# A change to a kernel

A Trainium2 kernel in Tile for eight cores. Each change is traced through the code before it is run; then its result is given, and at the end why.

## The inputs

From the reference program:

~~~python
kernel_name = 'mk_xattn_seq_d1_seqx_r4_9772ff'
~~~

The reference program's inputs, by name, type and shape, before any split over the cores:

~~~text
x: bfloat16 [16, 256, 256]
ctx_768: bfloat16 [16, 256, 192]
L0_xattn_ln1_g: bfloat16 [256]
L0_xattn_ln1_b: bfloat16 [256]
L0_xattn_ln2_g: bfloat16 [256]
L0_xattn_ln2_b: bfloat16 [256]
L0_xattn_ln3_g: bfloat16 [256]
L0_xattn_ln3_b: bfloat16 [256]
L0_xattn_sa_wq: bfloat16 [256, 1024]
L0_xattn_sa_wk: bfloat16 [256, 1024]
L0_xattn_sa_wv: bfloat16 [256, 1024]
L0_xattn_sa_wo: bfloat16 [1024, 256]
L0_xattn_sa_bo: bfloat16 [256]
L0_xattn_ca_wq: bfloat16 [256, 1024]
L0_xattn_ca_wk: bfloat16 [192, 1024]
L0_xattn_ca_wv: bfloat16 [192, 1024]
L0_xattn_ca_wo: bfloat16 [1024, 256]
L0_xattn_ca_bo: bfloat16 [256]
L0_xattn_ff_w1: bfloat16 [256, 2048]
L0_xattn_ff_b1: bfloat16 [2048]
L0_xattn_ff_w2: bfloat16 [1024, 256]
L0_xattn_ff_b2: bfloat16 [256]
~~~

## The kernel

This version passes the check below.

~~~python
from concourse import mybir
import concourse.bass as bass
from concourse.masks import make_identity
BF = mybir.dt.bfloat16
F32 = mybir.dt.float32
ALU = mybir.AluOpType
ACT = mybir.ActivationFunctionType
CORES = ("core_a", "core_b", "hbm")
P = 128
NB = 2
H = 16
EPS = 1e-5
def input_shard_spec():
    return {"x": (CORES, None, None), "ctx_768": (CORES, None, None)}
def kernel(tc, ins, outs):
    nc = tc.nc
    out = outs[0]
    g = lambda n: ins["L0_xattn_" + n]
    with (
        tc.sbuf_pool(name="const", bufs=1) as cst,
        tc.sbuf_pool(name="work", bufs=2) as wk,
        tc.psum_pool(name="psS", bufs=2) as psS,
        tc.psum_pool(name="psO", bufs=2) as psO,
        tc.psum_pool(name="psP", bufs=2) as psP,
    ):
        x = ins["x"]
        xt = []
        for b in range(NB):
            t = cst.tile([P, 2, 256], BF, name=f"x{b}")
            nc.sync.dma_start(out=t[:], in_=x[b].rearrange("(p j) d -> p j d", j=2))
            xt.append(t)
        vecs = cst.tile([28, 128], BF, name="vecs")
        r = 0
        for n in ("ln1_g", "ln1_b", "ln2_g", "ln2_b", "ln3_g", "ln3_b"):
            nc.scalar.dma_start(out=vecs[r : r + 2, :], in_=g(n)[:].rearrange("(c p) -> c p", p=128))
            r += 2
        nc.scalar.dma_start(out=vecs[12:28, :], in_=g("ff_b1")[:].rearrange("(c p) -> c p", p=128))
        def loadw(name, k, c, n):
            t = cst.tile([k, c, n], BF, name=name)
            nc.sync.dma_start(out=t[:], in_=g(name)[:, :].rearrange("(c k) n -> k c n", k=k))
            return t
        sa_wq = loadw("sa_wq", 128, 2, 1024)
        sa_wk = loadw("sa_wk", 128, 2, 1024)
        sa_wv = loadw("sa_wv", 128, 2, 1024)
        ct = []
        for b in range(NB):
            t = cst.tile([P, 2, 192], BF, name=f"c{b}")
            nc.sync.dma_start(out=t[:], in_=ins["ctx_768"][b].rearrange("(p j) d -> p j d", j=2))
            ct.append(t)
        ca_wk = loadw("ca_wk", 96, 2, 1024)
        ca_wv = loadw("ca_wv", 96, 2, 1024)
        sa_wo = loadw("sa_wo", 128, 8, 256)
        ca_wq = loadw("ca_wq", 128, 2, 1024)
        ca_wo = loadw("ca_wo", 128, 8, 256)
        ff_w1 = loadw("ff_w1", 128, 2, 2048)
        ff_w2 = loadw("ff_w2", 128, 8, 256)
        bias = {}
        for n in ("sa_bo", "ca_bo", "ff_b2"):
            t = cst.tile([P, 256], BF, name=n)
            nc.gpsimd.dma_start(out=t[:], in_=g(n)[:].unsqueeze(0).broadcast_to([P, 256]))
            bias[n] = t
        ident = cst.tile([P, P], BF, name="ident")
        make_identity(nc, ident[:])
        mhalf = cst.tile([P, 2], F32, name="mhalf")
        nc.gpsimd.memset(mhalf[:], -0.5)
        pv = psP.tile([P, 28], BF, name="pv", tag="pp")
        nc.tensor.transpose(pv[:], vecs[:], ident[:28, :28])
        vc = cst.tile([P, 28], F32, name="vc")
        nc.vector.tensor_copy(vc[:], pv[:])
        lng = lambda i, c: vc[:, 4 * i + c : 4 * i + c + 1]
        lnb = lambda i, c: vc[:, 4 * i + 2 + c : 4 * i + 3 + c]
        def layernorm_T(i, xin):
            st = wk.tile([P, 2, 6], F32, name="st")
            mv = wk.tile([P, 2, 2], F32, name="mv")
            for j in range(2):
                nc.vector.bn_stats(st[:, j, :], xin[:, j, :])
                nc.vector.bn_aggr(mv[:, j, :], st[:, j, :])
            ve = wk.tile([P, 2], F32, name="ve")
            nc.gpsimd.tensor_scalar(ve[:], mv[:, :, 1], EPS, None, ALU.add)
            rs = wk.tile([P, 2], F32, name="rs")
            nc.gpsimd.tensor_tensor(rs[:], ve[:], mhalf[:], ALU.pow)
            z = wk.tile([P, 2, 256], BF, name="z")
            pt = psP.tile([P, 2, 256], BF, name="pt", tag="pp")
            for j in range(2):
                nc.vector.tensor_scalar(z[:, j, :], xin[:, j, :], mv[:, j, 0:1], rs[:, j : j + 1], ALU.subtract, ALU.mult)
                for c in range(2):
                    nc.tensor.transpose(pt[:, c, j * 128 : (j + 1) * 128], z[:, j, c * 128 : (c + 1) * 128], ident[:])
            hT = wk.tile([P, 2, 256], BF, name="hT")
            for c in range(2):
                nc.vector.tensor_scalar(hT[:, c, :], pt[:, c, :], lng(i, c), lnb(i, c), ALU.mult, ALU.add)
            return hT
        evi = [0]
        def evac(o, i):
            evi[0] += 1
            if evi[0] % 3 == 0:
                nc.scalar.copy(o, i)
            else:
                nc.vector.tensor_copy(o, i)
        def projT(w, hT, name):
            o = wk.tile([P, 8, 256], BF, name=name)
            for m2 in range(4):
                ps = psP.tile([P, 2, 256], F32, name="ps", tag="pp")
                for mm in range(2):
                    m = m2 * 2 + mm
                    for c in range(2):
                        nc.tensor.matmul(ps[:, mm, :], w[:, c, m * 128 : (m + 1) * 128], hT[:, c, :], start=c == 0, stop=c == 1)
                evac(o[:, m2 * 2 : m2 * 2 + 2, :], ps[:])
            return o
        def projV(w, hT, name):
            o = wk.tile([P, 2, H, 65], BF, name=name)
            nc.gpsimd.memset(o[:, :, :, 64:65], 1.0)
            for kt in range(2):
                for hf in range(2):
                    ps = psP.tile([P, 8, 64], F32, name="ps", tag="pp")
                    for c in range(2):
                        nc.tensor.matmul(ps[:], hT[:, c, kt * 128 : (kt + 1) * 128], w[:, c, hf * 512 : (hf + 1) * 512], start=c == 0, stop=c == 1)
                    evac(o[:, kt, hf * 8 : (hf + 1) * 8, 0:64], ps[:])
            return o
        def attention(qT, kT, v):
            oT = wk.tile([P, 8, 256], BF, name="oT")
            for hp in range(8):
                s = psS.tile([P, 2, 2, 256], F32, name="s")
                for kt in range(2):
                    for j in range(2):
                        r = slice(64 * j, 64 * j + 64)
                        nc.tensor.matmul(s[:, j, kt, :], kT[r, hp, kt * 128 : (kt + 1) * 128], qT[r, hp, :], start=True, stop=True)
                p = wk.tile([P, 2, 2, 256], BF, name="p", bufs=3)
                nc.scalar.activation(p[:], s[:], ACT.Exp, scale=0.125)
                o = psO.tile([P, 2, 2, 65], F32, name="o")
                for qt in range(2):
                    for j in range(2):
                        for kt in range(2):
                            nc.tensor.matmul(o[:, qt, j, :], p[:, j, kt, qt * 128 : (qt + 1) * 128], v[:, kt, 2 * hp + j, :], start=kt == 0, stop=kt == 1)
                rec = wk.tile([P, 2, 2, 1], F32, name="rec")
                nc.vector.reciprocal(rec[:], o[:, :, :, 64:65])
                on = wk.tile([P, 2, 2, 64], BF, name="on", bufs=3)
                nc.vector.tensor_tensor(on[:], o[:, :, :, 0:64], rec[:].broadcast_to([P, 2, 2, 64]), ALU.mult)
                pt = psP.tile([P, 2, 128], BF, name="pt2", tag="pp")
                for qt in range(2):
                    nc.tensor.transpose(pt[:, qt, :], on[:, qt].rearrange("p a b -> p (a b)"), ident[:])
                nc.vector.tensor_copy(oT[:, hp, :], pt[:].rearrange("p a b -> p (a b)"))
            return oT
        def outproj(oT, w, res, name):
            ps = psP.tile([P, 2, 256], F32, name="ps", tag="pp")
            for qt in range(2):
                for c in range(8):
                    nc.tensor.matmul(ps[:, qt, :], oT[:, c, qt * 128 : (qt + 1) * 128], w[:, c, :], start=c == 0, stop=c == 7)
            o = wk.tile([P, 2, 256], F32, name=name)
            nc.vector.tensor_tensor(o[:], ps[:], res[:], ALU.add)
            return o
        def addbias(xin, b, name):
            o = wk.tile([P, 2, 256], F32, name=name)
            nc.gpsimd.tensor_tensor(o[:], xin[:], b[:].unsqueeze(1).broadcast_to([P, 2, 256]), ALU.add)
            return o
        def transpose_ctx(b):
            cT = wk.tile([96, 2, 256], BF, name="cT")
            pt = psP.tile([96, 2, 256], BF, name="pt", tag="pp")
            for j in range(2):
                for c in range(2):
                    nc.tensor.transpose(pt[:, c, j * 128 : (j + 1) * 128], ct[b][:, j, c * 96 : (c + 1) * 96], ident[:])
            nc.vector.tensor_copy(cT[:], pt[:])
            return cT
        fin = cst.tile([P, 4, 256], BF, name="fin")
        hT = [layernorm_T(0, xt[b]) for b in range(NB)]
        xb = [addbias(xt[b], bias["sa_bo"], "xb") for b in range(NB)]
        q = [None] * 2
        k = [None] * 2
        v = [None] * 2
        k2 = [None] * 2
        v2 = [None] * 2
        x1 = [None] * 2
        for b in range(NB):
            q[b] = projT(sa_wq, hT[b], "q")
            k[b] = projT(sa_wk, hT[b], "k")
            v[b] = projV(sa_wv, hT[b], "v")
        for b in range(NB):
            oT = attention(q[b], k[b], v[b])
            cT = transpose_ctx(b)
            k2[b] = projT(ca_wk, cT, "k2")
            v2[b] = projV(ca_wv, cT, "v2")
            x1[b] = outproj(oT, sa_wo, xb[b], "x1")
        for b in range(NB):
            h2 = layernorm_T(1, x1[b])
            xb1 = addbias(x1[b], bias["ca_bo"], "xb")
            q2 = projT(ca_wq, h2, "q")
            oT = attention(q2, k2[b], v2[b])
            x2 = outproj(oT, ca_wo, xb1, "x2")
            h3 = layernorm_T(2, x2)
            xb2 = addbias(x2, bias["ff_b2"], "xb")
            u = wk.tile([P, 8, 256], BF, name="u")
            for m in range(8):
                ps = psP.tile([P, 2, 256], F32, name="ps", tag="pp")
                for t in range(2):
                    mm = m + 8 * t
                    for c in range(2):
                        nc.tensor.matmul(ps[:, t, :], ff_w1[:, c, mm * 128 : (mm + 1) * 128], h3[:, c, :], start=c == 0, stop=c == 1)
                ge = wk.tile([P, 256], BF, name="ge")
                nc.scalar.activation(ge[:], ps[:, 1, :], ACT.Gelu, bias=vc[:, 20 + m : 21 + m])
                nc.vector.scalar_tensor_tensor(u[:, m, :], ps[:, 0, :], vc[:, 12 + m : 13 + m], ge[:], ALU.add, ALU.mult)
            ps = psP.tile([P, 2, 256], F32, name="ps", tag="pp")
            for qt in range(2):
                for c in range(8):
                    nc.tensor.matmul(ps[:, qt, :], u[:, c, qt * 128 : (qt + 1) * 128], ff_w2[:, c, :], start=c == 0, stop=c == 7)
            nc.vector.tensor_tensor(fin[:, 2 * b : 2 * b + 2, :], ps[:], xb2[:], ALU.add)
        every = cst.tile([P, 8, 1024], BF, name="every")
        with tc.collective(replica_groups=[list(range(8))], shared_outs=[every[:]], sems=1) as cc:
            (recv,) = cc.sems
            inc = cc.remote_dma_broadcast_einops(every[:], fin[:].rearrange("p a b -> p (a b)"), remote_sem=recv, repeat="R p f -> S p R f")
            cc.wait_inc(recv, inc, acquire=[every[:]])
        for b in range(NB):
            nc.sync.dma_start(
                out=out[:, :, :].rearrange("(r b) (p j) d -> b p r (j d)", b=2, j=2)[b],
                in_=every[:, :, b * 512 : (b + 1) * 512],
            )
~~~

## The check

Each version is built for the chip and then run in the instruction-level simulator with its race detector on. The run must end, and the outputs must be finite and agree with the reference within bounds. A version can fail by a data race, a semaphore race, a deadlock, NaN or inf, wrong values, a read of memory that it has not written, or a refusal by the build. The simulator fills memory that was never written with NaN and refuses most reads of bytes that still belong to an earlier tile. Tile gives a tile its slot at its first write; tiles of one tag take their slots in the order in which the code first writes them, while other ready work may be reordered; a deadlock over slots is found when the kernel is built.

## Change 1, to the kernel above

~~~diff
--- before.py
+++ after.py
@@ -10,205 +10,325 @@
 NB = 2
 H = 16
 EPS = 1e-5
+NWARM = 10
 def input_shard_spec():
     return {"x": (CORES, None, None), "ctx_768": (CORES, None, None)}
 def kernel(tc, ins, outs):
     nc = tc.nc
-    out = outs[0]
-    g = lambda n: ins["L0_xattn_" + n]
     with (
         tc.sbuf_pool(name="const", bufs=1) as cst,
         tc.sbuf_pool(name="work", bufs=2) as wk,
         tc.psum_pool(name="psS", bufs=2) as psS,
-        tc.psum_pool(name="psO", bufs=2) as psO,
+        tc.psum_pool(name="psO", bufs=1) as psO,
         tc.psum_pool(name="psP", bufs=2) as psP,
+        tc.manual_schedule(engines={mybir.EngineType.PE}),
     ):
-        x = ins["x"]
-        xt = []
+        emit(tc, nc, ins, outs[0], cst, wk, psS, psO, psP)
+def emit(tc, nc, ins, out, cst, wk, psS, psO, psP):
+    g = lambda n: ins["L0_xattn_" + n]
+    x = ins["x"]
+    vec1 = cst.tile([4, 128], BF, name="vec1")
+    vec2 = cst.tile([24, 128], BF, name="vec2")
+    def loadv(t, r, n, k):
+        nc.scalar.dma_start(out=t[r : r + k, :], in_=g(n)[:].rearrange("(c p) -> c p", p=128))
+    xt = [cst.tile([P, 2, 256], BF, name=f"x{b}") for b in range(NB)]
+    ct = [cst.tile([P, 2, 192], BF, name=f"c{b}") for b in range(NB)]
+    def loadx(b):
+        nc.sync.dma_start(out=xt[b][:], in_=x[b].rearrange("(p j) d -> p j d", j=2))
+    def loadc(b):
+        nc.sync.dma_start(out=ct[b][:], in_=ins["ctx_768"][b].rearrange("(p j) d -> p j d", j=2))
+    def loadw(name, k, c, n):
+        t = cst.tile([k, c, n], BF, name=name)
+        nc.sync.dma_start(out=t[:], in_=g(name)[:, :].rearrange("(c k) n -> k c n", k=k))
+        return t
+    loadx(0)
+    loadv(vec1, 0, "ln1_g", 2)
+    loadv(vec1, 2, "ln1_b", 2)
+    sa_wq = loadw("sa_wq", 128, 2, 1024)
+    sa_wk = loadw("sa_wk", 128, 2, 1024)
+    sa_wv = loadw("sa_wv", 128, 2, 1024)
+    loadx(1)
+    for i, n in enumerate(("ln2_g", "ln2_b", "ln3_g", "ln3_b")):
+        loadv(vec2, 2 * i, n, 2)
+    loadv(vec2, 8, "ff_b1", 16)
+    sa_wo = loadw("sa_wo", 128, 8, 256)
+    loadc(0)
+    loadc(1)
+    ca_wk = loadw("ca_wk", 96, 2, 1024)
+    ca_wv = loadw("ca_wv", 96, 2, 1024)
+    ca_wq = loadw("ca_wq", 128, 2, 1024)
+    ca_wo = loadw("ca_wo", 128, 8, 256)
+    ff_w1 = loadw("ff_w1", 128, 2, 2048)
+    ff_w2 = loadw("ff_w2", 128, 8, 256)
+    ident = cst.tile([P, P], BF, name="ident")
+    make_identity(nc, ident[:])
+    mhalf = cst.tile([P, 2], F32, name="mhalf")
+    nc.gpsimd.memset(mhalf[:], -0.5)
+    bias = {}
+    for n in ("sa_bo", "ca_bo", "ff_b2"):
+        t = cst.tile([P, 256], BF, name=n)
+        nc.gpsimd.dma_start(out=t[:], in_=g(n)[:].unsqueeze(0).broadcast_to([P, 256]))
+        bias[n] = t
+    warm = cst.tile([P, 512], BF, name="warm")
+    nc.vector.memset(warm[:], 0.0)
+    for _ in range(NWARM):
+        pw = psP.tile([P, 512], F32, name="pw", tag="pp")
+        nc.tensor.matmul(pw[:], warm[:, :128], warm[:], start=True, stop=True)
+    def vec_cols(t, n, name):
+        pv = psP.tile([P, n], BF, name="pv", tag="pp")
+        nc.tensor.transpose(pv[:], t[:], ident[:n, :n])
+        c = cst.tile([P, n], F32, name=name)
+        nc.vector.tensor_copy(c[:], pv[:])
+        return c
+    vcs = {}
+    def lngb(i, c):
+        t, o = (vcs[1], 0) if i == 0 else (vcs[2], 4 * (i - 1))
+        return t[:, o + c : o + c + 1], t[:, o + 2 + c : o + 3 + c]
+    def ln_stats(i, b, xin):
+        st = wk.tile([P, 2, 6], F32, name="st")
+        mv = wk.tile([P, 2, 2], F32, name="mv")
+        ve = wk.tile([P, 2], F32, name="ve")
+        rs = wk.tile([P, 2], F32, name="rs")
+        z = wk.tile([P, 2, 256], BF, name="z")
+        for j in range(2):
+            nc.vector.bn_stats(st[:, j, :], xin[:, j, :])
+            nc.vector.bn_aggr(mv[:, j, :], st[:, j, :])
+        nc.gpsimd.tensor_scalar(ve[:], mv[:, :, 1], EPS, None, ALU.add)
+        nc.gpsimd.tensor_tensor(rs[:], ve[:], mhalf[:], ALU.pow)
+        for j in range(2):
+            nc.vector.tensor_scalar(z[:, j, :], xin[:, j, :], mv[:, j, 0:1], rs[:, j : j + 1], ALU.subtract, ALU.mult)
+        return z
+    def ln_T(i, b, z):
+        pt = psP.tile([P, 2, 256], BF, name="pt", tag="pp")
+        for j in range(2):
+            for c in range(2):
+                nc.tensor.transpose(pt[:, c, j * 128 : (j + 1) * 128], z[:, j, c * 128 : (c + 1) * 128], ident[:])
+        hT = cst.tile([P, 2, 256], BF, name=f"hT{i}{b}")
+        for c in range(2):
+            gc, bc = lngb(i, c)
+            nc.vector.tensor_scalar(hT[:, c, :], pt[:, c, :], gc, bc, ALU.mult, ALU.add)
+        return hT
+    evi = [0]
+    def evac(o, i):
+        evi[0] += 1
+        if evi[0] % 5 in (0, 2):
+            nc.vector.tensor_copy(o, i)
+        else:
+            nc.scalar.copy(o, i)
+    def unitT(w, hT, o, m2):
+        ps = psP.tile([P, 2, 256], F32, name="ps", tag="pp")
+        for mm in range(2):
+            m = m2 * 2 + mm
+            for c in range(2):
+                nc.tensor.matmul(ps[:, mm, :], w[:, c, m * 128 : (m + 1) * 128], hT[:, c, :], start=c == 0, stop=c == 1)
+        evac(o[:, m2 * 2 : m2 * 2 + 2, :], ps[:])
+    def unitV(w, hT, o, kt, hf):
+        ps = psP.tile([P, 8, 64], F32, name="ps", tag="pp")
+        for c in range(2):
+            nc.tensor.matmul(ps[:], hT[:, c, kt * 128 : (kt + 1) * 128], w[:, c, hf * 512 : (hf + 1) * 512], start=c == 0, stop=c == 1)
+        evac(o[:, kt, hf * 8 : (hf + 1) * 8, 0:64], ps[:])
+    def newv(name):
+        o = cst.tile([P, 2, H, 65], BF, name=name)
+        nc.gpsimd.memset(o[:, :, :, 64:65], 1.0)
+        return o
+    newq = lambda name: cst.tile([P, 8, 256], BF, name=name)
+    T = {}
+    for a in "sc":
         for b in range(NB):
-            t = cst.tile([P, 2, 256], BF, name=f"x{b}")
-            nc.sync.dma_start(out=t[:], in_=x[b].rearrange("(p j) d -> p j d", j=2))
-            xt.append(t)
-        vecs = cst.tile([28, 128], BF, name="vecs")
-        r = 0
-        for n in ("ln1_g", "ln1_b", "ln2_g", "ln2_b", "ln3_g", "ln3_b"):
-            nc.scalar.dma_start(out=vecs[r : r + 2, :], in_=g(n)[:].rearrange("(c p) -> c p", p=128))
-            r += 2
-        nc.scalar.dma_start(out=vecs[12:28, :], in_=g("ff_b1")[:].rearrange("(c p) -> c p", p=128))
-        def loadw(name, k, c, n):
-            t = cst.tile([k, c, n], BF, name=name)
-            nc.sync.dma_start(out=t[:], in_=g(name)[:, :].rearrange("(c k) n -> k c n", k=k))
-            return t
-        sa_wq = loadw("sa_wq", 128, 2, 1024)
-        sa_wk = loadw("sa_wk", 128, 2, 1024)
-        sa_wv = loadw("sa_wv", 128, 2, 1024)
-        ct = []
-        for b in range(NB):
-            t = cst.tile([P, 2, 192], BF, name=f"c{b}")
-            nc.sync.dma_start(out=t[:], in_=ins["ctx_768"][b].rearrange("(p j) d -> p j d", j=2))
-            ct.append(t)
-        ca_wk = loadw("ca_wk", 96, 2, 1024)
-        ca_wv = loadw("ca_wv", 96, 2, 1024)
-        sa_wo = loadw("sa_wo", 128, 8, 256)
-        ca_wq = loadw("ca_wq", 128, 2, 1024)
-        ca_wo = loadw("ca_wo", 128, 8, 256)
-        ff_w1 = loadw("ff_w1", 128, 2, 2048)
-        ff_w2 = loadw("ff_w2", 128, 8, 256)
-        bias = {}
-        for n in ("sa_bo", "ca_bo", "ff_b2"):
-            t = cst.tile([P, 256], BF, name=n)
-            nc.gpsimd.dma_start(out=t[:], in_=g(n)[:].unsqueeze(0).broadcast_to([P, 256]))
-            bias[n] = t
-        ident = cst.tile([P, P], BF, name="ident")
-        make_identity(nc, ident[:])
-        mhalf = cst.tile([P, 2], F32, name="mhalf")
-        nc.gpsimd.memset(mhalf[:], -0.5)
-        pv = psP.tile([P, 28], BF, name="pv", tag="pp")
-        nc.tensor.transpose(pv[:], vecs[:], ident[:28, :28])
-        vc = cst.tile([P, 28], F32, name="vc")
-        nc.vector.tensor_copy(vc[:], pv[:])
-        lng = lambda i, c: vc[:, 4 * i + c : 4 * i + c + 1]
-        lnb = lambda i, c: vc[:, 4 * i + 2 + c : 4 * i + 3 + c]
-        def layernorm_T(i, xin):
-            st = wk.tile([P, 2, 6], F32, name="st")
-            mv = wk.tile([P, 2, 2], F32, name="mv")
-            for j in range(2):
-                nc.vector.bn_stats(st[:, j, :], xin[:, j, :])
-                nc.vector.bn_aggr(mv[:, j, :], st[:, j, :])
-            ve = wk.tile([P, 2], F32, name="ve")
-            nc.gpsimd.tensor_scalar(ve[:], mv[:, :, 1], EPS, None, ALU.add)
-            rs = wk.tile([P, 2], F32, name="rs")
-            nc.gpsimd.tensor_tensor(rs[:], ve[:], mhalf[:], ALU.pow)
-            z = wk.tile([P, 2, 256], BF, name="z")
-            pt = psP.tile([P, 2, 256], BF, name="pt", tag="pp")
-            for j in range(2):
-                nc.vector.tensor_scalar(z[:, j, :], xin[:, j, :], mv[:, j, 0:1], rs[:, j : j + 1], ALU.subtract, ALU.mult)
-                for c in range(2):
-                    nc.tensor.transpose(pt[:, c, j * 128 : (j + 1) * 128], z[:, j, c * 128 : (c + 1) * 128], ident[:])
-            hT = wk.tile([P, 2, 256], BF, name="hT")
+            T["q", a, b] = newq(f"q{a}{b}")
+            T["k", a, b] = newq(f"k{a}{b}")
+            T["v", a, b] = newv(f"v{a}{b}")
+            T["oT", a, b] = newq(f"oT{a}{b}")
+    hT = {}
+    cT = {}
+    W = {("q", "s"): sa_wq, ("k", "s"): sa_wk, ("v", "s"): sa_wv, ("q", "c"): ca_wq, ("k", "c"): ca_wk, ("v", "c"): ca_wv}
+    def src(t, a, b):
+        if a == "s":
+            return hT[0, b]
+        return hT[1, b] if t == "q" else cT[b]
+    def QK(t, a, b, u):
+        return lambda: unitT(W[t, a], src(t, a, b), T[t, a, b], u)
+    def V(a, b, kt, hf):
+        return lambda: unitV(W["v", a], src("v", a, b), T["v", a, b], kt, hf)
+    def tr_ctx(b):
+        t = cst.tile([96, 2, 256], BF, name=f"cT{b}")
+        pt = psP.tile([96, 2, 256], BF, name="pt", tag="pp")
+        for j in range(2):
             for c in range(2):
-                nc.vector.tensor_scalar(hT[:, c, :], pt[:, c, :], lng(i, c), lnb(i, c), ALU.mult, ALU.add)
-            return hT
-        evi = [0]
-        def evac(o, i):
-            evi[0] += 1
-            if evi[0] % 3 == 0:
-                nc.scalar.copy(o, i)
-            else:
-                nc.vector.tensor_copy(o, i)
-        def projT(w, hT, name):
-            o = wk.tile([P, 8, 256], BF, name=name)
-            for m2 in range(4):
-                ps = psP.tile([P, 2, 256], F32, name="ps", tag="pp")
-                for mm in range(2):
-                    m = m2 * 2 + mm
-                    for c in range(2):
-                        nc.tensor.matmul(ps[:, mm, :], w[:, c, m * 128 : (m + 1) * 128], hT[:, c, :], start=c == 0, stop=c == 1)
-                evac(o[:, m2 * 2 : m2 * 2 + 2, :], ps[:])
-            return o
-        def projV(w, hT, name):
-            o = wk.tile([P, 2, H, 65], BF, name=name)
-            nc.gpsimd.memset(o[:, :, :, 64:65], 1.0)
+                nc.tensor.transpose(pt[:, c, j * 128 : (j + 1) * 128], ct[b][:, j, c * 96 : (c + 1) * 96], ident[:])
+        evac(t[:], pt[:])
+        cT[b] = t
+    def addbias(xin, b, name):
+        o = cst.tile([P, 2, 256], F32, name=name)
+        nc.gpsimd.tensor_tensor(o[:], xin[:], b[:].unsqueeze(1).broadcast_to([P, 2, 256]), ALU.add)
+        return o
+    res = {}
+    zt = {}
+    def outproj_half(a, b, qt):
+        w = sa_wo if a == "s" else ca_wo
+        if qt == 0:
+            T["x", a, b] = cst.tile([P, 2, 256], F32, name=f"x{a}{b}")
+        o = T["x", a, b]
+        ps = psP.tile([P, 256], F32, name="ps", tag="pp")
+        for c in range(8):
+            nc.tensor.matmul(ps[:], T["oT", a, b][:, c, qt * 128 : (qt + 1) * 128], w[:, c, :], start=c == 0, stop=c == 7)
+        nc.vector.tensor_tensor(o[:, qt, :], ps[:], res[a, b][:, qt, :], ALU.add)
+        if qt == 1:
+            i = 1 if a == "s" else 2
+            zt[i, b] = ln_stats(i, b, o)
+            res["c" if a == "s" else "f", b] = addbias(o, bias["ca_bo" if a == "s" else "ff_b2"], f"res{a}{b}")
+    def OP(a, b, qt):
+        return lambda: outproj_half(a, b, qt)
+    def LNT(i, b):
+        def f():
+            hT[i, b] = ln_T(i, b, zt[i, b])
+        return f
+    groups = [(a, b, gi) for a in "sc" for b in range(NB) for gi in range(4)]
+    ptiles = {}
+    otile = {}
+    def S(n):
+        a, b, gi = groups[n]
+        qT, kT = T["q", a, b], T["k", a, b]
+        ss = []
+        for i in range(2):
+            hp = 2 * gi + i
+            s = psS.tile([P, 2, 2, 256], F32, name="s")
             for kt in range(2):
-                for hf in range(2):
-                    ps = psP.tile([P, 8, 64], F32, name="ps", tag="pp")
-                    for c in range(2):
-                        nc.tensor.matmul(ps[:], hT[:, c, kt * 128 : (kt + 1) * 128], w[:, c, hf * 512 : (hf + 1) * 512], start=c == 0, stop=c == 1)
-                    evac(o[:, kt, hf * 8 : (hf + 1) * 8, 0:64], ps[:])
-            return o
-        def attention(qT, kT, v):
-            oT = wk.tile([P, 8, 256], BF, name="oT")
-            for hp in range(8):
-                s = psS.tile([P, 2, 2, 256], F32, name="s")
-                for kt in range(2):
-                    for j in range(2):
-                        r = slice(64 * j, 64 * j + 64)
-                        nc.tensor.matmul(s[:, j, kt, :], kT[r, hp, kt * 128 : (kt + 1) * 128], qT[r, hp, :], start=True, stop=True)
-                p = wk.tile([P, 2, 2, 256], BF, name="p", bufs=3)
-                nc.scalar.activation(p[:], s[:], ACT.Exp, scale=0.125)
-                o = psO.tile([P, 2, 2, 65], F32, name="o")
-                for qt in range(2):
-                    for j in range(2):
-                        for kt in range(2):
-                            nc.tensor.matmul(o[:, qt, j, :], p[:, j, kt, qt * 128 : (qt + 1) * 128], v[:, kt, 2 * hp + j, :], start=kt == 0, stop=kt == 1)
-                rec = wk.tile([P, 2, 2, 1], F32, name="rec")
-                nc.vector.reciprocal(rec[:], o[:, :, :, 64:65])
-                on = wk.tile([P, 2, 2, 64], BF, name="on", bufs=3)
-                nc.vector.tensor_tensor(on[:], o[:, :, :, 0:64], rec[:].broadcast_to([P, 2, 2, 64]), ALU.mult)
-                pt = psP.tile([P, 2, 128], BF, name="pt2", tag="pp")
-                for qt in range(2):
-                    nc.tensor.transpose(pt[:, qt, :], on[:, qt].rearrange("p a b -> p (a b)"), ident[:])
-                nc.vector.tensor_copy(oT[:, hp, :], pt[:].rearrange("p a b -> p (a b)"))
-            return oT
-        def outproj(oT, w, res, name):
-            ps = psP.tile([P, 2, 256], F32, name="ps", tag="pp")
+                for j in range(2):
+                    r = slice(64 * j, 64 * j + 64)
+                    nc.tensor.matmul(s[:, j, kt, :], kT[r, hp, kt * 128 : (kt + 1) * 128], qT[r, hp, :], start=True, stop=True)
+            ss.append(s)
+        for i in range(2):
+            p = wk.tile([P, 2, 2, 256], BF, name="p", bufs=4)
+            nc.scalar.activation(p[:], ss[i][:], ACT.Exp, scale=0.125)
+            ptiles[n, i] = p
+    def AV(n):
+        a, b, gi = groups[n]
+        v = T["v", a, b]
+        o = psO.tile([P, 2, 512], F32, name="o")
+        otile[n] = o
+        for i in range(2):
+            p = ptiles[n, i]
+            hp = 2 * gi + i
+            ov = o[:, i, 0:260].rearrange("p (a b c) -> p a b c", a=2, b=2)
             for qt in range(2):
-                for c in range(8):
-                    nc.tensor.matmul(ps[:, qt, :], oT[:, c, qt * 128 : (qt + 1) * 128], w[:, c, :], start=c == 0, stop=c == 7)
-            o = wk.tile([P, 2, 256], F32, name=name)
-            nc.vector.tensor_tensor(o[:], ps[:], res[:], ALU.add)
-            return o
-        def addbias(xin, b, name):
-            o = wk.tile([P, 2, 256], F32, name=name)
-            nc.gpsimd.tensor_tensor(o[:], xin[:], b[:].unsqueeze(1).broadcast_to([P, 2, 256]), ALU.add)
-            return o
-        def transpose_ctx(b):
-            cT = wk.tile([96, 2, 256], BF, name="cT")
-            pt = psP.tile([96, 2, 256], BF, name="pt", tag="pp")
-            for j in range(2):
-                for c in range(2):
-                    nc.tensor.transpose(pt[:, c, j * 128 : (j + 1) * 128], ct[b][:, j, c * 96 : (c + 1) * 96], ident[:])
-            nc.vector.tensor_copy(cT[:], pt[:])
-            return cT
-        fin = cst.tile([P, 4, 256], BF, name="fin")
-        hT = [layernorm_T(0, xt[b]) for b in range(NB)]
-        xb = [addbias(xt[b], bias["sa_bo"], "xb") for b in range(NB)]
-        q = [None] * 2
-        k = [None] * 2
-        v = [None] * 2
-        k2 = [None] * 2
-        v2 = [None] * 2
-        x1 = [None] * 2
-        for b in range(NB):
-            q[b] = projT(sa_wq, hT[b], "q")
-            k[b] = projT(sa_wk, hT[b], "k")
-            v[b] = projV(sa_wv, hT[b], "v")
-        for b in range(NB):
-            oT = attention(q[b], k[b], v[b])
-            cT = transpose_ctx(b)
-            k2[b] = projT(ca_wk, cT, "k2")
-            v2[b] = projV(ca_wv, cT, "v2")
-            x1[b] = outproj(oT, sa_wo, xb[b], "x1")
-        for b in range(NB):
-            h2 = layernorm_T(1, x1[b])
-            xb1 = addbias(x1[b], bias["ca_bo"], "xb")
-            q2 = projT(ca_wq, h2, "q")
-            oT = attention(q2, k2[b], v2[b])
-            x2 = outproj(oT, ca_wo, xb1, "x2")
-            h3 = layernorm_T(2, x2)
-            xb2 = addbias(x2, bias["ff_b2"], "xb")
-            u = wk.tile([P, 8, 256], BF, name="u")
-            for m in range(8):
-                ps = psP.tile([P, 2, 256], F32, name="ps", tag="pp")
-                for t in range(2):
+                for j in range(2):
+                    for kt in range(2):
+                        nc.tensor.matmul(ov[:, qt, j, :], p[:, j, kt, qt * 128 : (qt + 1) * 128], v[:, kt, 2 * hp + j, :], start=kt == 0, stop=kt == 1)
+        ov = o[:, :, 0:260].rearrange("p i (a c) -> p i a c", a=4)
+        rec = recs[:, n]
+        nc.vector.reciprocal(rec[:], ov[:, :, :, 64:65])
+        on = wk.tile([P, 2, 4, 64], BF, name="on", bufs=3)
+        nc.vector.tensor_tensor(on[:], ov[:, :, :, 0:64], rec[:].broadcast_to([P, 2, 4, 64]), ALU.mult)
+        ptiles[n] = on
+    def TR(n):
+        a, b, gi = groups[n]
+        on = ptiles[n]
+        pt = psP.tile([P, 2, 2, 128], BF, name="pt2", tag="pp")
+        for i in range(2):
+            for qt in range(2):
+                nc.tensor.transpose(pt[:, i, qt, :], on[:, i, 2 * qt : 2 * qt + 2, :].rearrange("p a b -> p (a b)"), ident[:])
+        nc.vector.tensor_copy(T["oT", a, b][:, 2 * gi : 2 * gi + 2, :], pt[:].rearrange("p i a b -> p i (a b)"))
+    recs = cst.tile([P, 16, 2, 4, 1], F32, name="recs")
+    fin = [[cst.tile([P, 256], BF, name=f"fin{b}{qt}") for qt in range(2)] for b in range(NB)]
+    u = [cst.tile([P, 8, 256], BF, name=f"u{b}") for b in range(NB)]
+    def FF1(b, m2):
+        def f():
+            s = psS.tile([P, 2, 2, 256], F32, name="s")
+            h3 = hT[2, b]
+            for i in range(2):
+                m = 2 * m2 + i
+                for t in (1, 0):
                     mm = m + 8 * t
                     for c in range(2):
-                        nc.tensor.matmul(ps[:, t, :], ff_w1[:, c, mm * 128 : (mm + 1) * 128], h3[:, c, :], start=c == 0, stop=c == 1)
-                ge = wk.tile([P, 256], BF, name="ge")
-                nc.scalar.activation(ge[:], ps[:, 1, :], ACT.Gelu, bias=vc[:, 20 + m : 21 + m])
-                nc.vector.scalar_tensor_tensor(u[:, m, :], ps[:, 0, :], vc[:, 12 + m : 13 + m], ge[:], ALU.add, ALU.mult)
-            ps = psP.tile([P, 2, 256], F32, name="ps", tag="pp")
+                        nc.tensor.matmul(s[:, i, t, :], ff_w1[:, c, mm * 128 : (mm + 1) * 128], h3[:, c, :], start=c == 0, stop=c == 1)
+            for i in range(2):
+                m = 2 * m2 + i
+                ge = wk.tile([P, 256], BF, name="ge", bufs=4)
+                nc.scalar.activation(ge[:], s[:, i, 1, :], ACT.Gelu, bias=vcs[2][:, 16 + m : 17 + m])
+                nc.vector.scalar_tensor_tensor(u[b][:, m, :], s[:, i, 0, :], vcs[2][:, 8 + m : 9 + m], ge[:], ALU.add, ALU.mult)
+        return f
+    def FF2(b, qt):
+        def f():
+            ps = psP.tile([P, 256], F32, name="ps", tag="pp")
+            for c in range(8):
+                nc.tensor.matmul(ps[:], u[b][:, c, qt * 128 : (qt + 1) * 128], ff_w2[:, c, :], start=c == 0, stop=c == 7)
+            nc.vector.tensor_tensor(fin[b][qt][:], ps[:], res["f", b][:, qt, :], ALU.add)
+        return f
+    zt[0, 0] = ln_stats(0, 0, xt[0])
+    vcs[1] = vec_cols(vec1, 4, "lnc1")
+    hT[0, 0] = ln_T(0, 0, zt[0, 0])
+    zt[0, 1] = ln_stats(0, 1, xt[1])
+    for b in range(NB):
+        res["s", b] = addbias(xt[b], bias["sa_bo"], f"xb{b}")
+    def VEC2():
+        vcs[2] = vec_cols(vec2, 24, "lnc2")
+    CTX = lambda b: (lambda: tr_ctx(b))
+    s0 = [QK("q", "s", 0, 0), QK("k", "s", 0, 0)]
+    plan = {
+        0: [QK("q", "s", 0, 1), QK("k", "s", 0, 1), V("s", 0, 0, 0), V("s", 0, 1, 0)],
+        1: [QK("q", "s", 0, 2), QK("k", "s", 0, 2), V("s", 0, 0, 1), V("s", 0, 1, 1), LNT(0, 1)],
+        2: [QK("q", "s", 0, 3), QK("k", "s", 0, 3), QK("q", "s", 1, 0), QK("k", "s", 1, 0)],
+        3: [QK("q", "s", 1, 1), QK("k", "s", 1, 1), V("s", 1, 0, 0), V("s", 1, 1, 0)],
+        4: [QK("q", "s", 1, 2), V("s", 1, 0, 1), QK("k", "s", 1, 2), VEC2, V("s", 1, 1, 1), OP("s", 0, 0), OP("s", 0, 1)],
+        5: [QK("q", "s", 1, 3), QK("k", "s", 1, 3), CTX(0), QK("k", "c", 0, 0), V("c", 0, 0, 0)],
+        6: [CTX(1), V("c", 0, 1, 0), LNT(1, 0), QK("k", "c", 0, 1), QK("q", "c", 0, 0)],
+        7: [QK("q", "c", 0, 1), V("c", 0, 0, 1), V("c", 0, 1, 1), QK("k", "c", 0, 2)],
+        8: [QK("q", "c", 0, 2), QK("k", "c", 0, 3), QK("q", "c", 0, 3), OP("s", 1, 0), OP("s", 1, 1)],
+        9: [QK("k", "c", 1, 0), V("c", 1, 0, 0), V("c", 1, 1, 0)],
+        10: [QK("k", "c", 1, 1), LNT(1, 1), QK("q", "c", 1, 0)],
+        11: [QK("q", "c", 1, 1), QK("k", "c", 1, 2), V("c", 1, 0, 1)],
+        12: [V("c", 1, 1, 1), QK("q", "c", 1, 2), OP("c", 0, 0), OP("c", 0, 1)],
+        13: [QK("k", "c", 1, 3), QK("q", "c", 1, 3)],
+        14: [LNT(2, 0)],
+        15: [],
+    }
+    for f in s0:
+        f()
+    for n in range(16):
+        S(n)
+        fl = list(plan[n])
+        if n == 0:
+            for f in fl:
+                f()
+            continue
+        k1 = max(0, min(1, len(fl) - 2))
+        for f in fl[:k1]:
+            f()
+        AV(n - 1)
+        for f in fl[k1 : k1 + 2]:
+            f()
+        TR(n - 1)
+        for f in fl[k1 + 2 :]:
+            f()
+    groups8 = [list(range(8))]
+    every = [[cst.tile([P, 8, 256], BF, name=f"ev{b}{qt}") for qt in range(2)] for b in range(NB)]
+    with tc.collective(replica_groups=groups8, shared_outs=[every[b][qt][:] for b in range(NB) for qt in range(2)], sems=4) as cc:
+        incs = {}
+        def send(b, qt):
+            e = every[b][qt]
+            incs[b, qt] = cc.remote_dma_broadcast_einops(e[:], fin[b][qt][:], remote_sem=cc.sems[2 * b + qt], repeat="R p f -> S p R f")
+        FF1(0, 0)()
+        AV(15)
+        FF1(0, 1)()
+        TR(15)
+        outproj_half("c", 1, 0)
+        outproj_half("c", 1, 1)
+        FF1(0, 2)()
+        FF1(0, 3)()
+        FF2(0, 0)()
+        send(0, 0)
+        FF2(0, 1)()
+        send(0, 1)
+        LNT(2, 1)()
+        for m in range(4):
+            FF1(1, m)()
+        FF2(1, 0)()
+        send(1, 0)
+        FF2(1, 1)()
+        send(1, 1)
+        ov = out[:, :, :].rearrange("(r b) (p j) d -> b j p r d", b=2, j=2)
+        for b in range(NB):
             for qt in range(2):
-                for c in range(8):
-                    nc.tensor.matmul(ps[:, qt, :], u[:, c, qt * 128 : (qt + 1) * 128], ff_w2[:, c, :], start=c == 0, stop=c == 7)
-            nc.vector.tensor_tensor(fin[:, 2 * b : 2 * b + 2, :], ps[:], xb2[:], ALU.add)
-        every = cst.tile([P, 8, 1024], BF, name="every")
-        with tc.collective(replica_groups=[list(range(8))], shared_outs=[every[:]], sems=1) as cc:
-            (recv,) = cc.sems
-            inc = cc.remote_dma_broadcast_einops(every[:], fin[:].rearrange("p a b -> p (a b)"), remote_sem=recv, repeat="R p f -> S p R f")
-            cc.wait_inc(recv, inc, acquire=[every[:]])
-        for b in range(NB):
-            nc.sync.dma_start(
-                out=out[:, :, :].rearrange("(r b) (p j) d -> b p r (j d)", b=2, j=2)[b],
-                in_=every[:, :, b * 512 : (b + 1) * 512],
-            )
+                cc.wait_inc(cc.sems[2 * b + qt], incs[b, qt], acquire=[every[b][qt][:]])
+                nc.sync.dma_start(out=ov[b, qt], in_=every[b][qt][:])
~~~

### Trace

**Step 1. The hunks, in order.**
- `NWARM = 10`; `psO` goes to `bufs=1`; `tc.manual_schedule(engines={mybir.EngineType.PE})` keeps TensorE in written order. The body moves into `emit`.
- `vecs` splits into `vec1` [4,128] and `vec2` [24,128]. Loads are reordered, and ten warm matmuls go to tag `pp`.
- `layernorm_T` splits into `ln_stats` and `ln_T`; the projections split into `unitT` and `unitV`. Their results live in `cst` as `T[...]`.
- `outproj` becomes `outproj_half` per `qt`. Attention becomes `S`, `AV`, `TR` over 16 groups.
- FF becomes `FF1` (tag `s`) and `FF2`.
- `plan` interleaves the units, and from trip 1 on a driver cuts each list at `k1` around `AV` and `TR`.
- The collective has four `every` tiles, four semaphores and four sends.

**Step 2. PSUM.** `s` is [P,2,2,256] F32, 4 KiB, two banks, times two buffers: 4 banks. `o` is [P,2,512] F32, 2 banks, one buffer. `pp` tiles are at most 2 KiB, two buffers: 2 banks. The sum is 8 of 8. Each matmul output stays in one bank: `o[:, i, 0:260]` lies at the start of bank i. SBUF growth: weights 44 KiB, twelve q/k/oT tiles 48 KiB, four v tiles about 16 KiB, the rest small; far below the usable size.

**Step 3. Vector columns.** Are the indices right after the split? For i=1, `o = 0`: gains at 0..1 and biases at 2..3 of `vec2`, which `loadv(vec2, 2 * i, n, 2)` filled in that order. For i=2, offset 4. `ff_b1` starts at row 8, so `8 + m` and `16 + m` match the old `12 + m` and `20 + m`. Closed. `vcs[2]` is made by `VEC2` in plan 4, and its first use is `LNT(1, 0)` in plan 6.

**Step 4. Slots.** Could TensorE in fixed order starve on `p` with `bufs=4`? `S(n)` writes two `p`, while `AV(n-1)`, written after `S(n)`, still needs two. Four are live, and `S(n+1)` comes after `AV(n-1)`. It fits. For `z`, `bufs=2`: zt[0,0], zt[0,1], zt[1,0], zt[1,1], zt[2,0], zt[2,1]. The third is first written in plan 4, and its slot's reader `ln_T(0, 0, ...)` was issued before the loop. The fourth, in plan 8, follows `LNT(0, 1)` in plan 1. The fifth follows `LNT(1, 0)` in plan 6, and the sixth follows `LNT(1, 1)` in plan 10. No cycle. `o` with one buffer only waits for VectorE's reads of the previous group, whose inputs are already issued.

**Step 5. Scores before use.** `S(n)` needs unit gi of q and k. S(0): `s0`. S(1): plan 0. S(3): plan 2. S(4) needs q,k of (s,1,0): plan 2, whose source hT[0,1] is set by `LNT(0, 1)` at the end of plan 1. S(7): plan 5. S(8): k in plan 5, q in plan 6 after `LNT(1, 0)`. S(11): plan 8. S(12): plans 9 and 10. S(15): plan 13. All are written earlier than they are read.

**Step 6. Values before AV.** AV(0) and AV(1) need hf=0 of (s,0), from plan 0. AV(2), issued in trip 3, needs hf=1, from plan 1. AV(6) in trip 7 uses plan 4. AV(8) in trip 9 uses plans 5 and 6. AV(12) in trip 13 uses plan 9. AV(14) in trip 15 uses plans 11 and 12. The ones column comes from `newv`. Closed.

**Step 7. Output projections against TR.** `outproj_half` reads `T["oT", a, b][:, c, ...]` for c in 0..7. Only `TR` fills `oT`, two values of c per group: `[:, 2 * gi : 2 * gi + 2, :]`. So all of TR for gi=3 must be issued before either half. The driver runs `fl[:k1]`, AV, `fl[k1 : k1 + 2]`, TR, `fl[k1 + 2 :]`, with `k1 = max(0, min(1, len(fl) - 2))`.
- Trip 4: 7 entries, k1=1. Entry 0, AV(3), entries 1–2 (`V`, `QK`), TR(3), then `VEC2`, `V`, `OP("s", 0, 0)`, `OP("s", 0, 1)`. Both halves follow TR(3).
- Trip 8: 5 entries, k1=1. `QK`, AV(7), `QK`, `QK`, TR(7), then both `OP("s", 1, ...)`. In order.
- Trip 12: `[V("c", 1, 1, 1), QK("q", "c", 1, 2), OP("c", 0, 0), OP("c", 0, 1)]`, 4 entries, k1 = min(1, 2) = 1. Entry 0 is `V`; then AV(11); then entries 1–2, `QK` and `OP("c", 0, 0)`; then TR(11); then `OP("c", 0, 1)`.

Here `OP("c", 0, 0)` precedes TR(11). Group 11 is ("c", 0, 3), so TR(11) is the writer of `oT` c0 at c=6 and c=7.

**Step 8. Does anything else write those bytes?** `T["oT", "c", 0]` is `newq("oTc0")`, a `cst` tile of its own with one buffer and no memset. TR(8), TR(9), TR(10) in trips 9, 10, 11 write c 0..5. Columns 6 and 7 have no earlier writer. The half at qt=0 issues matmuls with `oT[:, 6, 0:128]` and `oT[:, 7, 0:128]` as the stationary operand.

Could the order be rescued? Dependencies are tracked from the access history as written, so this read has no producer for c=6,7, and TR(11)'s copy becomes a write that waits for the read. TensorE is also held to written order by `manual_schedule`. The stale read therefore happens on every schedule. The bytes were never written, so they hold NaN, and that would also spread through `x`, LN and FF of b=0.

**Step 9. The tail.** TR(15) precedes both `outproj_half("c", 1, ...)`; `LNT(2, 0)` in plan 14 follows zt[2,0] from trip 12; `LNT(2, 1)` follows the second half. `res["f", 0]` exists by then. Each send has its own semaphore, `cc.sems[2 * b + qt]`, and its own `fin` and `every` tile, and each wait precedes its output DMA. The internals of `remote_dma_broadcast_einops` are not shown.

**Step 10. Weighing.** PSUM, slots, scores, values and the collective close. The one certain fault is in trip 12, where the cut of a four-entry list puts `OP("c", 0, 0)` before TR(11), so it reads two never-written slices of `oTc0`. NaN in the outputs would be a consequence of the same read, met later. The forecast is a failure by a read of unwritten memory.

Verdict before the run: it reads memory that it has not written, or goes out of bounds (chance of passing: 3 in 100).

### Result

The version read memory that it had not written, or went out of bounds.

~~~text
concourse.bass_interp.WorkerFailure: Worker process crashed during simulation: 1 (exit code 1), 2 (exit code 1), 3 (exit code 1), 4 (exit code 1), 5 (exit code 1), 6 (exit code 1), 7 (exit code 1), 8 (exit code 1)
Worker 1 raised RuntimeError: Attempt to read data for sbuf tensor oTc0_197 (id: 39) accessed memory that's uninitialized
(The other workers' errors are in this exception's `raised`, and on stderr.)
~~~

## Trying a fix

Step 7 found this fault: worker 1's `oTc0_197` is the tile `T["oT", "c", 0]`, whose slices 6 and 7 `OP("c", 0, 0)` reads before `TR(11)`. A third projection ahead of both halves in `plan[12]` supplies the missing order; trips 4 and 8 need no change.

~~~diff
--- before.py
+++ after.py
@@ -279,6 +279,6 @@
         10: [QK("k", "c", 1, 1), LNT(1, 1), QK("q", "c", 1, 0)],
         11: [QK("q", "c", 1, 1), QK("k", "c", 1, 2), V("c", 1, 0, 1)],
-        12: [V("c", 1, 1, 1), QK("q", "c", 1, 2), OP("c", 0, 0), OP("c", 0, 1)],
-        13: [QK("k", "c", 1, 3), QK("q", "c", 1, 3)],
+        12: [V("c", 1, 1, 1), QK("q", "c", 1, 2), QK("k", "c", 1, 3), OP("c", 0, 0), OP("c", 0, 1)],
+        13: [QK("q", "c", 1, 3)],
         14: [LNT(2, 0)],
         15: [],
~~~

With five entries `k1` stays 1, so both halves sit at indices 3 and 4, after `TR(11)`. The moved unit needs only `cT[1]` from trip 6, and `S(15)` reads it later. Trip 13 has one entry, `k1` is 0, and it runs between `AV(12)` and `TR(12)`. No tile or slot is added. The remaining risk is a second fault in the tail or the four sends, which the crash may have hidden. Chance of passing: 88 in 100.

The patched version passed the check.

The run confirms that with both halves behind `TR(11)` the version ends with agreeing outputs, tail and four sends included; it was not run on a chip. The patch cures the fault and keeps the change: one of the two projections of trip 13 moves to trip 12, where it takes the place of `OP("c", 0, 0)` between `AV(11)` and `TR(11)`. Starting list 13 with the two `OP` entries would also order them. "needs only `cT[1]`" is false: the unit also reads `ca_wk`, which is loaded before the loop.

## Why change 1 failed

The deciding rule, a write before the read, comes from the code and the message: Tile derives order from the accesses as written, so a producer written later cannot feed an earlier read. The passing kernel was protected because `outproj` ran after `attention` had filled all eight `hp`. On a chip (not run) the failing program would multiply leftover SBUF bytes into `xc0`, so its values would be wrong.

The trace in hindsight. Step 7 decided it, and step 8 closed it by ruling out any earlier writer of the two slices.

A statement in step 2 is false, without effect on the verdict: it calls the rest of SBUF small and the sum far below the usable size. The remaining tiles (four `every` tiles 16 KiB, the F32 `res` and `T["x", ...]` tiles 20 KiB, `u` 8 KiB, `p` 8 KiB and the smaller ones) come to about 77 KiB. The sum is therefore about 185 KiB per partition, against the roughly 208 KiB that the Trainium skill's page "SBUF — State Buffer" gives as usable; it fits, but not by far. Recounted: 44 KiB of weights, twelve 4 KiB tiles, 8 PSUM banks, the `z` slots, the plan numbers in steps 5 and 6, and the cuts of trips 4, 8 and 12 all agree with the code.

Step 9 left the send internals open as not printed. The failure settles nothing there, while the pass of the patched version shows that tail running in the simulator.

To carry over. When a driver slices a work list by position around a producer such as `TR`, recompute the slice for each list length and check that every consumer falls after the last writer of all the indices it reads.
